# A change to a kernel

A Trainium2 kernel in raw Bass. Each change is traced through the code before it is run; then its result is given, and at the end why.

## The inputs

From the reference program:

~~~python
kernel_name = 'mk_gnn_ffn_d2_gnn_r16_ba2c1b'
~~~

The reference program's inputs, by name, type and shape:

~~~text
x: float32 [3125, 512]
src: int32 [50000]
dst: int32 [50000]
L0_gnn_Ws: float32 [8, 512, 64]
L0_gnn_Wb: float32 [8, 64]
L0_gnn_a_w: float32 [8, 128]
L0_gnn_a_b: float32 [8]
L0_ffn_Wr: float32 [512, 8]
L0_ffn_W1: float32 [8, 512, 128]
L0_ffn_b1: float32 [8, 128]
L0_ffn_W2: float32 [8, 128, 512]
L0_ffn_b2: float32 [8, 512]
L1_gnn_W_l: float32 [512, 512]
L1_gnn_W_r: float32 [512, 512]
L1_gnn_b: float32 [512]
L1_ffn_gate_w: float32 [64, 512]
L1_ffn_w1: float32 [64, 512, 256]
L1_ffn_w3: float32 [64, 512, 256]
L1_ffn_w2: float32 [64, 256, 512]
L1_ffn_sw1: float32 [512, 512]
L1_ffn_sw3: float32 [512, 512]
L1_ffn_sw2: float32 [512, 512]
~~~

## The kernel

This version passes the check below. Parts that the changes do not touch are left out, as marked.

~~~python
from contextlib import ExitStack
import numpy as np
import concourse.bass as bass
from concourse import mybir
ALU = mybir.AluOpType
ACT = mybir.ActivationFunctionType
AX = mybir.AxisListType
F32 = mybir.dt.float32
BF16 = mybir.dt.bfloat16
I32 = mybir.dt.int32
U32 = mybir.dt.uint32
ds = bass.ds
P = 128
N = 3125
D = 512
KT = D // P
NT = -(-N // P)
# ... lines 18 to 20 left out
H0 = 8
HD = D // H0
SUP = 2
NSUP = -(-E // (P * SUP))
# ... lines 25 to 27 left out
NIT = NSUP + NX
HC = HD + 1
RW = H0 * HC + 2
NI2 = NIT // 2
BIG = 1.0e30
# ... lines 33 to 35 left out
E1, F1, TOP, CAP1 = 64, 256, 2, 1024
# ... lines 37 to 66 left out
def wait(eng, sem, value):
    if not isinstance(value, int) or value > 0:
        eng.wait_ge(sem, value)
# ... lines 70 to 72 left out
    def __init__(self, eng, sem, base=0):
        self.eng, self.sem, self.base, self.n = eng, sem, base, 0
# ... lines 75 to 86 left out
    def sb(self, name, shape, dt=F32):
        return self.ctx.enter_context(self.nc.sbuf_tensor(f"{self.name}_{name}", shape, dt))
    def ps(self, name, shape, dt=F32):
        return self.ctx.enter_context(self.nc.psum_tensor(f"{self.name}_{name}", shape, dt))
    def sem(self, name):
        s = self.ctx.enter_context(self.nc.semaphore(f"{self.name}_{name}"))
        self.sems.append(s.num)
        return s
# ... lines 95 to 131 left out
        ch, vv = Chain(v, self.stat, n * 2), self.nc.vector
# ... lines 133 to 137 left out
        ch, vv = Chain(v, self.inv, n), self.nc.vector
# ... lines 139 to 146 left out
def build(nc, a, out):
# ... lines 148 to 161 left out
    with ExitStack() as top:
        sb = lambda name, shape, dt=F32: top.enter_context(nc.sbuf_tensor(name, shape, dt))
        K = Shared()
        K.ident = sb("ident", [P, P])
        K.iota = sb("iota", [P, P])
        K.ones = sb("ones", [P, P])
        K.part = sb("part", [P, 1])
        K.src = sb("src_of_item", [P, NIT * SUP], I32)
        K.rel = sb("rel_of_item", [P, NIT * SUP])
        K.blk = sb("blk_of_item", [1, NIT], I32)
        K.rdeg = sb("rdeg", [P, NT, 1])
        K.a3 = sb("a3", [P, NT, 3, H0], BF16)
        with nc.sbuf_tensor("acc", [P, NT, RW], F32) as acc:
            phase_first(nc, K, a, tab0, esrc, edst, reld, pend, pqd, acc)
            phase_gat(nc, K, tab0, reld, pend, pqd, acc)
            with nc.sbuf_tensor("logits0", [P, NT, E0], F32) as lg:
# ... lines 178 to 187 left out
        with nc.sbuf_tensor("own", [P, NT, D], F32) as own:
            with nc.sbuf_tensor("acc1", [P, NT, D], F32) as acc:
                phase_aggregate(nc, K, "g1", tab2, acc, a, own)
# ... lines 191 to 198 stand in the diff
    FX = 6
    HB = H0 // 2 * HC
    WHOLE = (NSUP - 1) * SUP * P
    assert 2 * NI2 == NIT and NI2 <= P
    with Phase(nc, "fi") as p:
# ... lines 204 to 211 left out
        xT = p.sb("xT", [P, 2, D])
        row = p.sb("row", [P, RB, RW])
        score = p.sb("score", [P, NT, H0])
        res = p.sb("res", [P, NT, H0])
# ... lines 216 to 225 left out
        nb = p.sb("nb", [NI2, 2])
        dup = p.sb("dup", [NI2, 2, 2])
        di = p.sb("di", [NI2, 2, ND, SUP * P], I32)
        df = p.sb("df", [NI2, 2, ND, SUP * P])
        relf = p.sb("relf", [NI2, 2, SUP * P])
        relb = p.sb("relb", [NI2, 2, SUP * P], BF16)
        pp = p.sb("pp", [NI2, 2, SUP, 4, P])
        psT = [p.ps(f"psT{u}", [P, D]) for u in range(2)]
        psS = [p.ps(f"psS{u}", [P, 2, D]) for u in range(2)]
        psX = p.ps("psX", [P, D])
        psY = p.ps("psY", [P, D])
        psL, psK = psX[0:NI2, 0:NSUP], psX[0:1, 256:256 + NIT]
# ... lines 238 to 243 stand in the diff
        lastb = p.sem("lastb")
        spread = p.sem("spread")
        levels = p.sem("levels")
        counted = p.sem("counted")
        blocks = p.sem("blocks")
        ech = p.sem("ech")
        got = p.gather_sem("got")
        reldone = p.sem("reldone")
        pens = p.sem("pens")
        pst = p.sem("pst")
        rst = p.sem("rst")
        cleared = p.sem("cleared")
        itemt = p.sem("itemt")
        blkread = p.sem("blkread")
        wch = p.sem("wch")
        wready = p.sem("wready")
        xl = [p.sem(f"xl{q}") for q in range(FX)]
        normed = p.sem("normed")
        turned = p.sem("turned")
        copied = p.sem("copied")
        projected = p.sem("projected")
        kept = p.sem("kept")
# ... lines 266 to 269 left out
        def _(g):
# ... lines 271 to 275 left out
            for j in range(3):
                nc.gpsimd.iota(ip[:, j, :], [[NI2, 2]], base=j - 1, channel_multiplier=1,
                               allow_small_or_imprecise_dtypes=True).then_inc(firsts, 1)
            nc.gpsimd.memset(K.ident[:], 0.0).then_inc(idz, 1)
            nc.gpsimd.iota(K.iota[:], [[1, P]], base=0, channel_multiplier=0,
                           allow_small_or_imprecise_dtypes=True).then_inc(consts, 1)
            nc.gpsimd.iota(K.part[:], [[0, 1]], base=0, channel_multiplier=1,
                           allow_small_or_imprecise_dtypes=True).then_inc(consts, 1)
            g.wait_ge(idz, 1)
            nc.gpsimd.affine_select(out=K.ident[:], in_=K.ident[:], compare_op=ALU.not_equal, fill=1.0,
                                    base=0, pattern=[[-1, P]], channel_multiplier=1).then_inc(consts, 1)
            g.wait_ge(counted, 1)
            for q in range(2):
# ... lines 289 to 304 stand in the diff
                m = n - 4
# ... lines 306 to 316 stand in the diff
                            for j, k, e in ((0, 1, P - 1), (1, 3, 0)):
                                s.dma_start(pqd[j, q * NI2 * SUP:(q + 1) * NI2 * SUP].rearrange("(p h) -> p h", h=SUP),
                                            pp[:, q, :, k, e]).then_inc(pst, 16)
# ... lines 320 to 324 left out
        def _(c):
# ... lines 326 to 328 left out
            for t, lo, src in ((edst[0], 1, 0), (edst[2], 0, 1)):
                c.dma_start(rows(flat(t)[lo:lo + WHOLE]), rows(a["dst"][src:src + WHOLE])).then_inc(edge, 16)
# ... lines 331 to 333 left out
            for t, lo, hi, v in ((esrc, E, ESLOT, 0), (edst[1], E, ESLOT, 1), (edst[0], 0, 1, 2), (edst[0], E + 1, ESLOT, 1),
                                 (edst[2], E - 1, ESLOT - 1, 1), (edst[2], ESLOT - 1, ESLOT, 2)):
                c.dma_start(flat(t)[lo:hi].unsqueeze(0), pad[:, v, 0:hi - lo]).then_inc(edge, 16)
# ... lines 337 to 343 left out
            for n in range(NT + 2):
# ... lines 345 to 347 left out
                if 0 <= m < NT:
                    c.wait_ge(ln.ready, m + 1)
                    wait(c, turned, m - 1)
# ... lines 351 to 353 left out
                if 0 <= m < NT:
# ... lines 355 to 357 left out
                    c.wait_ge(turned, m + 1)
                    wait(c, projected, m - 1)
                    nc.scalar.activation(xT[:, m % 2, :], psT[m % 2][:], ACT.Copy).then_inc(copied, 1)
        @b.tensor
        def _(t):
            tens = nc.tensor
            id2 = K.ident[0:NI2, 0:NI2]
            t.wait_ge(consts, 4)
            for n in range(NT + 1):
                if n < NT:
                    t.wait_ge(normed, n + 1)
                    wait(t, copied, n - 1)
                    for kt in range(KT):
# ... lines 371 to 379 stand in the diff
                    wait(t, kept, m - 1)
                    for kt in range(KT):
                        lhs = xT[:, m % 2, kt * P:(kt + 1) * P]
                        tens.matmul(psS[m % 2][:, 0, 0:HB], lhs, w[:, kt, 0:HB], start=(kt == 0), stop=(kt == KT - 1))
# ... lines 384 to 395 stand in the diff
                        for h in range(SUP):
                            cols = slice((q * SUP + h) * NI2, (q * SUP + h + 1) * NI2)
                            tens.transpose(psX[:, cols], df[:, q, 0, h * P:(h + 1) * P], id2)
                            ins = tens.transpose(psY[:, cols], relf[:, q, h * P:(h + 1) * P], id2)
                    ins.then_inc(itemt, 1)
        @b.vector
        def _(v):
            vv = nc.vector
            nc.vector.memset(K.ones[:], 1.0).then_inc(consts, 1)
# ... lines 405 to 408 left out
            def scores_of(kt):
                src = (w[:, kt, 0:H0 * HC].rearrange("p (h c) -> p h c", c=HC) if kt < KT else wb[:])[:, :, 0:HD]
                wc(vv.tensor_tensor(prod[:, kt % 2], src.unsqueeze(1).to_broadcast([P, 2, H0, HD]), halves, ALU.mult))
                own = w[:, kt, 0:H0 * HC].rearrange("p (h c) -> p h c", c=HC)[:, :, HD:HC] if kt < KT else wb[:, :, HD:HC]
# ... lines 413 to 429 stand in the diff
                        ch(vv.tensor_scalar(junk[:], psL, ip[:, j, q:q + 1], 0.0, ALU.is_lt, ALU.add,
                                            accum_out=cnt[:, j, q:q + 1]))
                vv.tensor_copy(cnti[:], cnt[:, 1]).then_inc(counted, 1)
                vv.tensor_tensor(bcol[:], ip[:, 1], cnt[:, 1], ALU.subtract).then_inc(counted, 1)
                v.wait_ge(counted, 2)
# ... lines 435 to 471 stand in the diff
                    ps_of = lambda t: t[:, q * SUP * NI2:(q + 1) * SUP * NI2].rearrange("p (h i) -> p i h", h=SUP)
# ... lines 473 to 481 stand in the diff
                m = n - 1
                if 0 <= m < NT:
                    ln.finish(v, m, m % 2, normed)
                m = n - 3
                if 0 <= m < NT:
                    v.wait_ge(projected, m + 1)
                    wait(v, st[m % RB], 16 * (m // RB))
# ... lines 489 to 504 stand in the diff
OR = 4
HA = 4
def phase_gat(nc, K, tab0, reld, pend, pqd, acc):
    NG = len(GI)
    TG = max(GI) * SUP
    HV = H0 - HA
    HW = RW // 2
    LEAD = max(GI) + 4
# ... lines 513 to 518 stand in the diff
            r = (GS[g] * SUP + j) % RING
            k = min(tiles(g) - j, RING - r)
# ... lines 521 to 523 left out
    with Phase(nc, "g0") as p:
        LV = 2 * H0 * TG + 2
        G = p.sb("G", [P, RING, RW])
        oh = p.sb("oh", [P, OR, SUP, P])
        ot = p.sb("ot", [P, 2, TG * P], BF16)
        pen = p.sb("pen", [P, 2, 4, P])
# ... lines 530 to 532 left out
        pqr = p.sb("pqr", [1, 2, NIT * SUP])
        z = p.sb("z", [P, TG, H0])
# ... lines 535 to 548 stand in the diff
        psP = [p.ps(f"psP{u}", [P, D]) for u in range(2)]
        psZ = psM[:, 0:P]
        psI = psM[:, P:P + 2]
        psC = psM[:, P + 8:3 * P + 10]
        psF = psD[:, 3 * P + 8:3 * P + 8 + H0]
# ... lines 554 to 564 left out
        fch = p.sem("fch")
        fb = p.sem("fb")
# ... lines 567 to 573 stand in the diff
        mch = p.sem("mch")
        dd = p.sem("dd")
# ... lines 576 to 578 left out
        ft = p.sem("ft")
        scl = p.sem("scl")
# ... lines 581 to 591 left out
        def _(s):
            s.dma_start(pqr[:], pqd.rearrange("d t -> (d t)").unsqueeze(0).rearrange("o (d t) -> o d t", d=2)).then_inc(rl, 16)
            for g in range(NG):
                u, T, t0 = g % 2, tiles(g), GS[g] * SUP
                wait(s, td, g - 1)
                s.dma_start(ot[:, u, 0:T * P], reld.rearrange("i e -> (i e)")[t0 * P:(t0 + T) * P]
                            .partition_broadcast(P)).then_inc(ol[u], 16)
                wait(s, dd, g - 1)
                for h in range(H0):
                    s.dma_start(pen[h * T:(h + 1) * T, u], pend[t0:t0 + T]).then_inc(pl[u], 16)
                s.wait_ge(start, 1)
                s.dma_start(heads(pq[:, vb(g), fwd(T)])[:, :, 1:T],
                            pqd[0:1, t0:t0 + T - 1].unsqueeze(1).to_broadcast([1, H0, T - 1])).then_inc(pl[u], 16)
                s.dma_start(heads(pq[:, vb(g), bwd(T)])[:, :, 0:T - 1],
                            pqd[1:2, t0 + 1:t0 + T].unsqueeze(1).to_broadcast([1, H0, T - 1])).then_inc(pl[u], 16)
# ... lines 607 to 614 left out
        def _(t):
            tens = nc.tensor
            def targets(g, i):
# ... lines 618 to 621 left out
                blk = t.value_load(K.blk[0:1, i:i + 1], min_val=0, max_val=NT - 1)
# ... lines 623 to 628 left out
            def turn_scores(g):
# ... lines 630 to 633 left out
                tens.transpose(psZ[0:n, :], zz[:, 0:n], K.ident[:]).then_inc(zt, 1)
            def turn_ends(g):
                n = H0 * tiles(g)
                t.wait_ge(fb, g + 1)
                tens.transpose(psC[0:1, 0:n], F[0:n, P - 1:P], K.ident[0:n, 0:n])
                tens.transpose(psC[0:1, P:P + n], B[0:n, 0:1], K.ident[0:n, 0:n]).then_inc(ct, 1)
            def turn_carries(g):
                T = tiles(g)
# ... lines 642 to 644 left out
                tens.transpose(psI[0:n, 0:1], C[:, fwd(T)], K.ident[0:1, 0:1])
                tens.transpose(psI[0:n, 1:2], C[:, bwd(T)], K.ident[0:1, 0:1]).then_inc(ci, 1)
            def turn_weights(g):
# ... lines 648 to 663 stand in the diff
                    for h in range(SUP):
                        ins = tens.matmul(psA[u][:, f, 0:HW], oh[:, n % OR, h, :], G[:, r + h, f * HW:(f + 1) * HW],
# ... lines 666 to 668 left out
            for i in range(GS[0], GS[1]):
# ... lines 670 to 673 left out
            turn_weights(0)
            for i in range(GS[1], GS[2]):
# ... lines 676 to 688 stand in the diff
                    k = n - max(GS[g] - LEAD, GS[g - 1] - 4)
                    if 0 <= k < GI[g] // 2:
                        targets(g, GS[g] + 2 * k)
                        targets(g, GS[g] + 2 * k + 1)
        @b.scalar
        def _(c):
            sc = nc.scalar
            def weights(g):
                T = tiles(g)
                n = H0 * T
                if g:
                    c.wait_ge(dmd, g)
                    wait(c, ft, g - 1)
                    sc.activation(fx[:], dm[:], ACT.Exp).then_inc(fxd, 1)
# ... lines 703 to 708 stand in the diff
                                        psP[g % 2][:, 0:n].rearrange("p (h t) -> p t h", h=H0)[:, o:o + k, :], ACT.Copy)
                ins.then_inc(pc, 1)
            def scale(n):
                for h in range(SUP):
                    r = (n * SUP + h) % RING
                    for hd in range(HV, H0):
                        x = G[:, r, hd * HC:hd * HC + HD]
# ... lines 716 to 725 stand in the diff
        @b.vector
        def _(v):
            vv = nc.vector
            kz, kf, kc, km = Chain(v, zch), Chain(v, fch), Chain(v, cch), Chain(v, mch)
            vv.memset(V[:], -BIG)
            vv.memset(neg[:], -1.0)
            vv.memset(pq[:], -BIG).then_inc(start, 1)
            v.wait_ge(start, 1)
            def scores(g):
                T = tiles(g)
                n = H0 * T
                v.wait_ge(td, g + 1)
                wait(v, ft, g - 1)
# ... lines 739 to 741 left out
                v.wait_ge(gs[g % 3], 16 * sum(tiles(j) for j in range(g % 3, g + 1, 3)))
# ... lines 743 to 750 left out
            def scans(g):
# ... lines 752 to 755 left out
                vv.tensor_tensor_scan(B[0:n, ::-1], pen[0:n, u, 2, ::-1], F[0:n, ::-1], -BIG, ALU.add, ALU.max).then_inc(fb, 1)
            def carries(g):
                T, w_, t0 = tiles(g), vb(g), GS[g] * SUP
# ... lines 759 to 764 left out
                vv.tensor_tensor_scan(C[:, fwd(T)], pq[:, w_, fwd(T)], V[:, w_, fwd(T)], -BIG, ALU.add, ALU.max)
                vv.tensor_tensor_scan(C[:, bwd(T)][:, ::-1], pq[:, w_, bwd(T)][:, ::-1], V[:, w_, bwd(T)][:, ::-1],
                                      -BIG, ALU.add, ALU.max).then_inc(cr, 1)
# ... lines 768 to 770 left out
                if g:
                    came = heads(V[:, w_, fwd(T)])[:, :, 0]
                    kc(vv.scalar_tensor_tensor(mn[:], heads(C[:, bwd(T)])[:, :, 0], pqr[:, 1, t0:t0 + 1], firsts[:, :, 0],
                                               ALU.add, ALU.max))
# ... lines 775 to 792 stand in the diff
                r = n * SUP % RING
                wait(v, summed, n - OR + 1)
                vv.tensor_tensor(oh[:, n % OR], K.iota[:].unsqueeze(1).to_broadcast([P, SUP, P]),
                                 K.rel[:, n * SUP:(n + 1) * SUP].unsqueeze(2).to_broadcast([P, SUP, P]), ALU.is_equal)
                if n in GS:
                    v.wait_ge(pc, GS.index(n) + 1)
                g = next(g for g in range(NG) if GS[g] <= n < GS[g + 1])
                j = (n - GS[g]) * SUP
                w = psP[g % 2][:, 0:H0 * tiles(g)].rearrange("p (h t) -> p t h", h=H0)[:, j:j + SUP, 0:HV]
                x = G[:, r:r + SUP, 0:HV * HC].rearrange("p t (h c) -> p t h c", c=HC)[:, :, :, 0:HD]
                vv.tensor_tensor(x, x, w.unsqueeze(3).to_broadcast([P, SUP, HV, HD]), ALU.mult).then_inc(ready, 1)
            def add(n):
                u = n % 2
                blk = v.value_load(K.blk[0:1, n:n + 1], min_val=0, max_val=NT - 1)
                wait(v, added, n)
                if n and n in GS:
# ... lines 809 to 812 left out
                    v.wait_ge(ft, g)
                    vv.tensor_tensor(x, x, psF.unsqueeze(2).to_broadcast([P, H0, HC]), ALU.mult).then_inc(scl, 1)
                    v.wait_ge(scl, g)
                v.wait_ge(summed, n + 1)
                a1 = acc[:, ds(blk, 1), :].rearrange("p o (f c) -> p (o f) c", f=2)
                vv.tensor_tensor(a1, a1, psA[u][:, :, 0:HW], ALU.add).then_inc(added, 1)
            def turned_onehots(g):
                u, n = g % 2, tiles(g) * P
                v.wait_ge(ol[u], 16 * (g // 2) + 16)
                vv.tensor_scalar(ot[:, u, 0:n], ot[:, u, 0:n], K.part[:], None, ALU.is_equal).then_inc(od, 1)
# ... lines 823 to 825 left out
            turned_onehots(1)
            carries(0)
# ... lines 828 to 840 stand in the diff
                for g in range(2, NG):
                    if n == max(GS[g] - LEAD, GS[g - 1] - 4):
# ... lines 843 to 846 left out
GQ = 10
OB = 5
def phase_aggregate(nc, K, name, table, acc, a, own):
    with Phase(nc, name) as p:
        G = p.sb("G", [P, GQ, SUP, D])
        oh = p.sb("oh", [P, OB, SUP, P])
        psA = [p.ps(f"psA{u}", [P, D]) for u in range(2)]
        got = [p.gather_sem(f"got{q}") for q in range(GQ)]
# ... lines 855 to 864 left out
        wl = p.sem("wl")
        xl = [p.sem(f"xl{u}") for u in range(2)]
        turned = p.sem("turned")
        copied = p.sem("copied")
        prod = p.sem("prod")
        kept = p.sem("kept")
# ... lines 871 to 895 left out
        def _(g):
            for n in range(NIT):
                q = n % GQ
                wait(g, summed, n - GQ + 1)
                for h in range(SUP):
                    j = n * SUP + h
                    g.indirect_dma_start(G[:, q, h, :], None, table,
                                         bass.IndirectOffsetOnAxis(K.src[:, j:j + 1], 0)).then_inc(got[q], 16)
        @b.sync
        def _(s):
            s.dma_start(wr[:], a["L1_gnn_W_r"].rearrange("(k p) d -> p k d", p=P)).then_inc(wl, 16)
            s.dma_start(bb[:], a["L1_gnn_b"].partition_broadcast(P)).then_inc(wl, 16)
            def turn(k):
                for i, tile, half, u in owns(k):
                    wait(s, turned, i - 1)
# ... lines 911 to 915 left out
        def _(c):
            def turn(k):
                for i, tile, half, u in owns(k):
                    c.wait_ge(turned, i + 1)
                    wait(c, prod, i - 1)
                    nc.scalar.activation(xrT[:, u, :], psU[u][:], ACT.Copy).then_inc(copied, 1)
# ... lines 922 to 925 left out
        def _(t):
            def item(n, k, q):
                u = q % 2
                t.wait_ge(ready, n + 1)
                t.wait_ge(got[q], k * 32 + 32)
# ... lines 931 to 934 left out
            def between(k, q):
                for i, tile, half, u in owns(k):
                    if q == (5, 1)[u]:
# ... lines 938 to 942 left out
                        ins.then_inc(turned, 1)
                    if q == (7, 3)[u]:
                        t.wait_ge(copied, i + 1)
                        wait(t, kept, i - 1)
# ... lines 947 to 950 left out
            t.wait_ge(wl, 32)
            quads(t, item, ((OWN_TURNS, None),), between)
        @b.vector
        def _(v):
            vv = nc.vector
            vv.memset(acc[:], 0.0).then_inc(zero, 1)
# ... lines 957 to 962 left out
            def add(n, k, q):
                u = q % 2
                blk = v.value_load(K.blk[0:1, ds(n, 1)], min_val=0, max_val=NT - 1)
# ... lines 966 to 990 left out
def phase_attend(nc, K, a, acc, xmid, tab1, lg):
    with Phase(nc, "at") as p:
# ... lines 993 to 1001 left out
        wl = p.sem("wl")
# ... lines 1003 to 1005 left out
        turned = p.sem("turned")
# ... lines 1007 to 1015 left out
        def _(s):
            s.dma_start(wr[:], a["L0_ffn_Wr"].rearrange("(kt p) e -> p kt e", p=P)).then_inc(wl, 16)
            def step(n, k, q):
# ... lines 1019 to 1021 left out
                m, km, qm = back(n, k, q, 3, XB)
# ... lines 1023 to 1029 left out
        def _(c):
            def step(n, k, q):
# ... lines 1032 to 1034 left out
                m, km, qm = back(n, k, q, 1, XB)
                um = qm % 2
# ... lines 1037 to 1053 left out
        def _(t):
            t.wait_ge(wl, 16)
            def step(n, k, q):
# ... lines 1057 to 1063 left out
                m, um = n - 1, 1 - u
# ... lines 1065 to 1073 left out
        def _(v):
# ... lines 1075 to 1081 left out
            def step(n, k, q):
# ... lines 1083 to 1099 left out
                m, um = n - 4, u
# ... lines 1101 to 1110 left out
        sb = lambda name, shape, dt=F32: self.ctx.enter_context(self.nc.sbuf_tensor(f"ew_{name}", shape, dt))
# ... lines 1112 to 1128 left out
def phase_route0(nc, K, lg, tab1, sid, a, ew):
# ... lines 1130 to 1133 left out
    S = 16
    with Phase(nc, "r0") as p:
# ... lines 1136 to 1146 left out
        up = p.sb("up", [P, E0], I32)
# ... lines 1148 to 1307 left out
def phase_experts0(nc, K, a, tab1, sid, xmid, ew):
# ... lines 1309 to 1312 left out
    with Phase(nc, "e0") as p:
# ... lines 1314 to 1316 left out
        xT = p.sb("xT", [P, 2, KT, CAP0])
# ... lines 1318 to 1323 left out
        hd = p.sem("hd"); act = p.sem("act"); yd = p.sem("yd"); yb = p.sem("yb"); yr = p.sem("yr"); sca = p.gather_sem("sca")
# ... lines 1325 to 1438 left out
def phase_sage(nc, K, a, acc, own, xmid, tab3, ys, s13, s2, top, tix):
    XB = 4
# ... lines 1441 to 1453 left out
    with Phase(nc, "sg") as p:
# ... lines 1455 to 1460 left out
        xT = p.sb("xT", [P, 2, KT, P])
        h = p.sb("h", [P, 2, D])
        sg = p.sb("sg", [P, 2, D])
# ... lines 1464 to 1473 left out
        wl = p.sem("wl")
# ... lines 1475 to 1483 left out
        turned = p.sem("turned")
        cop = p.sem("cop")
        prod = p.sem("prod")
        hs = p.sem("hs")
        sgd = p.sem("sgd")
# ... lines 1489 to 1658 left out
NW = 4
FT = F1 // P
def phase_moe(nc, K, a, xmid, tab3, xsh, ys, xnT, s13, s2, top, tix, out):
# ... lines 1662 to 1665 left out
    XB = 4
# ... lines 1667 to 1670 left out
    with Phase(nc, "mo") as p:
# ... lines 1672 to 1683 left out
        eX, eH, eU, eY = psA, psB, psY, psR
        with ExitStack() as r1:
            rb = lambda name, shape, dt=F32: r1.enter_context(nc.sbuf_tensor(f"mo_{name}", shape, dt))
# ... lines 1687 to 1689 left out
            oh = rb("oh", [P, TOP, NT, E1], BF16)
# ... lines 1691 to 1720 left out
        xT = p.sb("xT", [P, 2, KT, P])
        sg = p.sb("sg", [P, 2, F1])
        hh = p.sb("hh", [P, 2, F1])
# ... lines 1724 to 1750 left out
        got = [p.gather_sem(f"got{q}") for q in range(NW)]
        wl = [p.sem(f"wl{q}") for q in range(NW)]
        vl = [p.sem(f"vl{q}") for q in range(NW)]
        st = [p.sem(f"st{q}") for q in range(NW)]
        turned = p.sem("turned")
        cop = p.sem("cop")
        up = p.sem("up")
        sgd = p.sem("sgd")
        hd = p.sem("hd")
        ht = p.sem("ht")
        hc = p.sem("hc")
# ... lines 1762 to 1772 left out
        def prev(n, k, q, j):
            return n - j, k + (q - j) // NW, (q - j) % NW
        def n_ok(n, q, j):
            if ended[0]:
                return q < j
            return not isinstance(n, int) or n >= j
# ... lines 1779 to 1792 left out
        def up_load(s, n, k, q, e):
            wait(s, up, n - NW + 1)
            for j, nm in enumerate(("L1_ffn_w1", "L1_ffn_w3")):
                s.dma_start(w13[:, q, :, j * F1:(j + 1) * F1],
                            a[nm][ds(e, 1)].rearrange("o (k p) f -> p (o k) f", p=P)).then_inc(wl[q], 16)
# ... lines 1798 to 1836 left out
        def _(q_):
# ... lines 1838 to 1841 left out
            def gather(n):
                wait(q_, turned, n - NW + 1)
                q_.indirect_dma_start(g[:, n % NW, :], None, tab3,
                                      bass.IndirectOffsetOnAxis(slot[:, n:n + 1], 0)).then_inc(got[n % NW], 16)
# ... lines 1846 to 1860 left out
        def shared_up(t, j, f):
            tiles = groups[j]
# ... lines 1863 to 1880 left out
        def _(t):
# ... lines 1882 to 1890 left out
            def overs():
                t.wait_ge(oqd, 1)
                tens.matmul(psR[1][0:1, 0:P], oq[:], K.ident[:], start=True, stop=True).then_inc(ovd, 1)
# ... lines 1894 to 1899 left out
            def turn():
                t.wait_ge(idd, 1)
                tens.transpose(psR[1][:, 0:NI1], idf[:], K.ident[0:NI1, 0:NI1]).then_inc(idt, 1)
# ... lines 1903 to 1910 left out
            shared_down(t, G1 - 1)
            t.wait_ge(routed, 1)
# ... lines 1913 to 1918 stand in the diff
                    t.wait_ge(cop, m + 1)
                    t.wait_ge(wl[qm], km * 32 + 32)
                    wait(t, hd, m - 1)
                    for kt in range(KT):
                        ins = tens.matmul(eH[um][:], xT[:, um, kt, :], w13[:, qm, kt, :],
                                          start=(kt == 0), stop=(kt == KT - 1))
# ... lines 1925 to 1942 stand in the diff
                    wait(t, yc, m - 1)
                    for c in range(FT):
                        ins = tens.matmul(eY[um][:], hT[:, um, c, :], w2[:, qm, c, :], start=(c == 0), stop=(c == FT - 1))
# ... lines 1946 to 1954 left out
        def _(c_):
            def shared_act(c):
                w_ = len(groups[c // KT]) * P
                c_.wait_ge(ab, c + 1)
                wait(c_, shd, c - 1)
                nc.scalar.activation(ssg[:, c % 2, 0:w_], psA[c % 2][:, 0:w_], ACT.Sigmoid).then_inc(ssd, 1)
            for c in range(G1 * KT):
# ... lines 1962 to 1972 stand in the diff
                    c_.wait_ge(ht, m + 1)
# ... lines 1974 to 1984 stand in the diff
                    c_.dma_start(ys[ds(m * P, P), :], y[:, qm, :]).then_inc(st[qm], 16)
            nt = run(c_, 3, step)
            shared_act(G1 * KT)
            for q in range(NW):
                c_.wait_ge(st[q], nt * 16 + 16)
            nc.scalar.activation(fin[:], K.part[0:1, :], ACT.Copy).then_inc(allst, 1)
# ... lines 1991 to 1993 left out
        def _(v):
# ... lines 1995 to 2022 left out
            vv.tensor_tensor(both[:], oh[:, 0], oh[:, 1], ALU.add).then_inc(bothd, 1)
# ... lines 2024 to 2093 left out
            lo = qf[:, 1].rearrange("p t k -> p (t k)")
# ... lines 2095 to 2126 left out
            def step(n, k, q):
                m, km, qm = prev(n, k, q, 1)
                um = qm % 2
# ... lines 2130 to 2135 left out
                m, km, qm = prev(n, k, q, 2)
                um = qm % 2
# ... lines 2138 to 2188 left out
~~~

## The check

Each version is built for the chip and then run in the instruction-level simulator with its race detector on. The run must end, and the outputs must be finite and agree with the reference within bounds. A version can fail by a data race, a semaphore race, a deadlock, NaN or inf, wrong values, a read of memory that it has not written, or a refusal by the build. The simulator fills memory that was never written with NaN and refuses most reads of bytes that still belong to an earlier tile.

## Change 1, to the kernel above

~~~diff
--- before.py
+++ after.py
@@ -191,8 +191,10 @@
                 phase_sage(nc, K, a, acc, own, xmid, tab3, ys, s13, s2, best, tix)
             phase_moe(nc, K, a, xmid, tab3, xsh, ys, own, s13, s2, best, tix, out)
 XB = 4
-EDGE_AT = 5
+EDGE_AT = 6
 READY_AT = 3
+CL = 2
+LATE = 2
 def phase_first(nc, K, a, tab0, esrc, edst, reld, pend, pqd, acc):
     ND = 4
     RB = 3
@@ -238,6 +240,8 @@
         consts = p.sem("consts")
         idz = p.sem("idz")
         wl = p.sem("wl")
+        wk = [p.sem(f"wk{kt}") for kt in range(KT)]
+        awl = p.sem("awl")
         padr = p.sem("padr")
         edge = p.sem("edge")
         firsts = p.sem("firsts")
@@ -289,16 +293,14 @@
                 for j, t in enumerate((esrc, edst[0], edst[1], edst[2])):
                     g.indirect_dma_start(di[:, q, j, :], None, t,
                                          bass.IndirectOffsetOnAxis(cnti[:, q:q + 1], 0)).then_inc(got, 16)
-            nc.gpsimd.memset(acc[:], 0.0).then_inc(cleared, 1)
-            g.wait_ge(cleared, 1)
             g.wait_ge(got, 2 * ND * 16)
         @b.sync
         def _(s):
             s.dma_start(aw[:].rearrange("p h d -> p (h d)"),
-                        a["L0_gnn_a_w"].rearrange("h d -> (h d)").partition_broadcast(P)).then_inc(wl, 16)
+                        a["L0_gnn_a_w"].rearrange("h d -> (h d)").partition_broadcast(P)).then_inc(awl, 16)
             for kt in range(KT):
                 s.dma_start(w[:, kt, 0:H0 * HC].rearrange("p (h c) -> p h c", c=HC)[:, :, 0:HD],
-                            a["L0_gnn_Ws"][:, kt * P:(kt + 1) * P, :].rearrange("h p d -> p h d")).then_inc(wl, 16)
+                            a["L0_gnn_Ws"][:, kt * P:(kt + 1) * P, :].rearrange("h p d -> p h d")).then_inc(wk[kt], 16)
             s.dma_start(wb[:, :, 0:HD], a["L0_gnn_Wb"].partition_broadcast(P)).then_inc(wl, 16)
             s.dma_start(ab[:], a["L0_gnn_a_b"].partition_broadcast(P)).then_inc(wl, 16)
             for n in range(NT + 4):
@@ -306,11 +308,12 @@
                 if 0 <= m < NT:
                     s.wait_ge(kept, m + 1)
                     s.dma_start(tab0[m * P:(m + 1) * P, :], row[:, m % RB, :]).then_inc(st[m % RB], 16)
-                if n == EDGE_AT + 1:
+                if n == EDGE_AT + 6:
                     s.wait_ge(reldone, 1)
                     s.dma_start(reld.rearrange("(q p) e -> p q e", q=2), relb[:]).then_inc(rst, 16)
-                    s.wait_ge(pens, 1)
-                    for q in range(2):
+                for q in range(2):
+                    if n == EDGE_AT + 9 + 2 * q:
+                        s.wait_ge(pens, q + 1)
                         s.dma_start(pend[q * NI2 * SUP:(q + 1) * NI2 * SUP].rearrange("(p h) j e -> p (h j e)", h=SUP),
                                     pp[:, q].rearrange("p h j e -> p (h j e)")).then_inc(pst, 16)
                         with nc.allow_non_contiguous_dma(reason="one word per tile"):
@@ -371,9 +374,10 @@
                         ins = tens.transpose(psT[n % 2][:, kt * P:(kt + 1) * P], xn[:, n % 2, kt * P:(kt + 1) * P], K.ident[:])
                     ins.then_inc(turned, 1)
                 if n == 1:
+                    t.wait_ge(wready, 1)
+                if n == 2:
                     t.wait_ge(spread, 1)
                     tens.matmul(psL, K.ones[0:1, 0:NI2], b0f[:], start=True, stop=True).then_inc(levels, 1)
-                    t.wait_ge(wready, 1)
                 m = n - 1
                 if 0 <= m < NT:
                     t.wait_ge(copied, m + 1)
@@ -384,12 +388,12 @@
                         ins = tens.matmul(psS[m % 2][:, 1, 0:HB + H0], lhs, w[:, kt, HB:2 * HB + H0],
                                           start=(kt == 0), stop=(kt == KT - 1))
                     ins.then_inc(projected, 1)
-                if n == 2:
+                if n == 4:
                     t.wait_ge(counted, 2)
                     for q in range(2):
                         ins = tens.matmul(psK[:, q * NI2:(q + 1) * NI2], bcol[:, q:q + 1], id2, start=True, stop=True)
                     ins.then_inc(blocks, 1)
-                if n == EDGE_AT + 2:
+                if n == EDGE_AT + 4:
                     t.wait_ge(reldone, 1)
                     t.wait_ge(blkread, 1)
                     for q in range(2):
@@ -413,17 +417,16 @@
                 dst = w[:, kt, H0 * HC:H0 * HC + H0] if kt < KT else cst[:]
                 vv.tensor_reduce(own, prod[:, kt % 2, 0], AX.X, ALU.add)
                 return vv.tensor_reduce(dst, prod[:, kt % 2, 1], AX.X, ALU.add)
-            def columns():
-                v.wait_ge(wl, 16 * (KT + 3))
-                scores_of(0)
-                scores_of(1)
+            def columns(kt):
+                v.wait_ge(wk[kt], 16)
+                return scores_of(kt)
+            def levels_of():
                 v.wait_ge(lastb, 16)
                 v.wait_ge(firsts, 4)
                 ch(vv.tensor_single_scalar(b0i[:], b0i[:], 7, ALU.arith_shift_right))
                 ch(vv.tensor_copy(b0f[:], b0i[:]))
                 vv.scalar_tensor_tensor(b0f[:], b0f[:], float(NT - 1), srow[:], ALU.min, ALU.add).then_inc(spread, 1)
-                scores_of(2)
-                scores_of(3).then_inc(wready, 1)
+            def counts():
                 v.wait_ge(levels, 1)
                 for j in range(3):
                     for q in range(2):
@@ -435,37 +438,52 @@
                 vv.tensor_scalar(nb[:], bcol[:], -float(P), None, ALU.mult)
                 ch(vv.tensor_tensor(dup[:, 0], cnt[:, 0], cnt[:, 1], ALU.is_equal))
                 ch(vv.tensor_tensor(dup[:, 1], cnt[:, 1], cnt[:, 2], ALU.is_equal))
+            def biases():
+                v.wait_ge(wl, 32)
                 wc(scores_of(KT))
                 wc(vv.tensor_tensor(cst[:], cst[:], ab[:], ALU.add))
                 wc(vv.memset(row[:, :, H0 * HC:H0 * HC + 1], 1.0))
-            def edges():
-                v.wait_ge(got, 2 * ND * 16)
-                ch(vv.tensor_copy(df[:], di[:]))
-                for q in range(2):
-                    ins = vv.tensor_scalar(relf[:, q], df[:, q, 2], nb[:, q:q + 1], None, ALU.add)
-                ch(ins)
-                vv.tensor_copy(relb[:], relf[:]).then_inc(reldone, 1)
-                for q in range(2):
-                    for k, j in ((0, 1), (2, 3)):
-                        ins = vv.tensor_tensor(pp[:, q, :, k, :], df[:, q, 2].rearrange("p (h e) -> p h e", h=SUP),
-                                               df[:, q, j].rearrange("p (h e) -> p h e", h=SUP), ALU.not_equal)
-                ch(ins)
-                for q in range(2):
-                    vv.tensor_tensor(pp[:, q, 0, 0, 0:1], pp[:, q, 0, 0, 0:1], dup[:, 0, q:q + 1], ALU.max)
-                    ins = vv.tensor_tensor(pp[:, q, SUP - 1, 2, P - 1:P], pp[:, q, SUP - 1, 2, P - 1:P], dup[:, 1, q:q + 1],
-                                           ALU.max)
-                ch(ins)
-                for q in range(2):
-                    ins = vv.tensor_scalar(pp[:, q, :, 0::2, :], pp[:, q, :, 0::2, :], -BIG, None, ALU.mult)
-                ch(ins)
-                for q in range(2):
+            def edges(part):
+                if part == 0:
+                    v.wait_ge(got, 2 * ND * 16)
+                    ch(vv.tensor_copy(df[:], di[:]))
+                if part == 1:
+                    for q in range(2):
+                        ins = vv.tensor_scalar(relf[:, q], df[:, q, 2], nb[:, q:q + 1], None, ALU.add)
+                    ch(ins)
+                    vv.tensor_copy(relb[:], relf[:]).then_inc(reldone, 1)
+                    v.wait_ge(blocks, 1)
+                    vv.tensor_copy(K.blk[:], psK).then_inc(blkread, 1)
+                if part == 2:
+                    for q in range(2):
+                        for k, j in ((0, 1), (2, 3)):
+                            ins = vv.tensor_tensor(pp[:, q, :, k, :], df[:, q, 2].rearrange("p (h e) -> p h e", h=SUP),
+                                                   df[:, q, j].rearrange("p (h e) -> p h e", h=SUP), ALU.not_equal)
+                    ch(ins)
+                if part == 3:
+                    for q in range(2):
+                        vv.tensor_tensor(pp[:, q, 0, 0, 0:1], pp[:, q, 0, 0, 0:1], dup[:, 0, q:q + 1], ALU.max)
+                        ins = vv.tensor_tensor(pp[:, q, SUP - 1, 2, P - 1:P], pp[:, q, SUP - 1, 2, P - 1:P],
+                                               dup[:, 1, q:q + 1], ALU.max)
+                    ch(ins)
+                    for q in range(2):
+                        ins = vv.tensor_scalar(pp[:, q, :, 0::2, :], pp[:, q, :, 0::2, :], -BIG, None, ALU.mult)
+                    ch(ins)
+                if part in (4, 5):
+                    q = part - 4
                     for h in range(SUP):
                         f, r = pp[:, q, h, 0, :], pp[:, q, h, 2, ::-1]
                         vv.tensor_tensor_scan(pp[:, q, h, 1, :], f, f, 0.0, ALU.add, ALU.min)
                         ins = vv.tensor_tensor_scan(pp[:, q, h, 3, ::-1], r, r, 0.0, ALU.add, ALU.min)
-                ins.then_inc(pens, 1)
-                v.wait_ge(blocks, 1)
-                vv.tensor_copy(K.blk[:], psK).then_inc(blkread, 1)
+                    ins.then_inc(pens, 1)
+            def spread_scores(lo, hi):
+                v.wait_ge(kept, hi)
+                s_, r_ = score[:, lo:hi, :], res[:, lo:hi, :]
+                ch(vv.tensor_copy(K.a3[:, lo:hi, 0, :], s_))
+                ch(vv.tensor_tensor(r_, s_, K.a3[:, lo:hi, 0, :], ALU.subtract))
+                ch(vv.tensor_copy(K.a3[:, lo:hi, 1, :], r_))
+                ch(vv.tensor_tensor(r_, r_, K.a3[:, lo:hi, 1, :], ALU.subtract))
+                ch(vv.tensor_copy(K.a3[:, lo:hi, 2, :], r_))
             def items():
                 v.wait_ge(itemt, 1)
                 for q in range(2):
@@ -473,9 +491,17 @@
                     to = slice(q * SUP * NI2, (q + 1) * SUP * NI2)
                     vv.tensor_copy(K.src[:, to].rearrange("p (i h) -> p i h", h=SUP), ps_of(psX))
                     vv.tensor_copy(K.rel[:, to].rearrange("p (i h) -> p i h", h=SUP), ps_of(psY))
+            v.wait_ge(awl, 16)
+            columns(0)
+            columns(1)
             for n in range(NT + 3):
                 if n == READY_AT:
-                    columns()
+                    columns(2)
+                    columns(3).then_inc(wready, 1)
+                    levels_of()
+                    biases()
+                if n == READY_AT + 1:
+                    counts()
                 if n < NT:
                     v.wait_ge(xl[n % FX], (n // FX) * 16 + 16)
                     ln.stats(v, n, n % 2, xt[:, n % FX, :])
@@ -489,16 +515,18 @@
                     vv.tensor_tensor(row[:, m % RB, 0:H0 * HC].rearrange("p (g c) -> p g c", g=2), psS[m % 2][:, :, 0:HB],
                                      wb[:].rearrange("p (g h) c -> p g (h c)", g=2), ALU.add)
                     vv.tensor_tensor(score[:, m, :], psS[m % 2][:, 1, HB:HB + H0], cst[:], ALU.add).then_inc(kept, 1)
-                if n == EDGE_AT:
-                    edges()
-                if n == EDGE_AT + 3:
+                if EDGE_AT <= n < EDGE_AT + 6:
+                    edges(n - EDGE_AT)
+                if n == EDGE_AT + 6:
                     items()
-            v.wait_ge(kept, NT)
-            ch(vv.tensor_copy(K.a3[:, :, 0, :], score[:]))
-            ch(vv.tensor_tensor(res[:], score[:], K.a3[:, :, 0, :], ALU.subtract))
-            ch(vv.tensor_copy(K.a3[:, :, 1, :], res[:]))
-            ch(vv.tensor_tensor(res[:], res[:], K.a3[:, :, 1, :], ALU.subtract))
-            ch(vv.tensor_copy(K.a3[:, :, 2, :], res[:]))
+                if n >= EDGE_AT + 7:
+                    lo = (n - EDGE_AT - 7) * CL
+                    ins = vv.memset(acc[:, lo:min(lo + CL, NT), :], 0.0) if lo < NT else None
+                if n == NT + 2 - LATE:
+                    spread_scores(0, NT - LATE)
+            spread_scores(NT - LATE, NT)
+            vv.memset(acc[:, NT - 1:NT, :], 0.0).then_inc(cleared, 1)
+            v.wait_ge(cleared, 1)
 GI = (4,) + (8,) * 26 + (4, 4)
 GS = tuple(sum(GI[:j]) for j in range(len(GI) + 1))
 RING = 40
@@ -513,6 +541,8 @@
     assert GS[-1] == NIT and RING % SUP == 0 and TG * H0 == P
     def tiles(g):
         return GI[g] * SUP
+    def step_of(g, k):
+        return GS[g] - 6 + k if GI[g - 1] == max(GI) else min(GS[g] - 3 + k, GS[g] - 1)
     def runs(g):
         j, out = 0, []
         while j < tiles(g):
@@ -535,14 +565,12 @@
         zz = p.sb("zz", [P, P])
         F = p.sb("F", [P, P])
         B = p.sb("B", [P, P])
-        cin = p.sb("cin", [P, 2])
         df = p.sb("df", [P, P])
         pT = p.sb("pT", [P, P])
         mn = p.sb("mn", [1, H0])
         dm = p.sb("dm", [1, H0])
         fx = p.sb("fx", [1, H0])
         neg = p.sb("neg", [1, H0])
-        ohf = p.sb("ohf", [1, 2, P])
         psA = [p.ps(f"psA{u}", [P, 2, D]) for u in range(2)]
         psD = p.ps("psD", [P, D])
         psM = p.ps("psM", [P, D])
@@ -567,7 +595,6 @@
         ct = p.sem("ct")
         cch = p.sem("cch")
         cr = p.sem("cr")
-        ohd = p.sem("ohd")
         dmd = p.sem("dmd")
         fxd = p.sem("fxd")
         ci = p.sem("ci")
@@ -648,16 +675,18 @@
                 n = H0 * tiles(g)
                 t.wait_ge(pe, g + 1)
                 tens.transpose(psP[g % 2][:, 0:n], pT[0:n, :], K.ident[0:n, 0:n]).then_inc(pt, 1)
-                if g:
-                    t.wait_ge(fxd, g)
-                    t.wait_ge(ohd, g)
-                    wait(t, scl, g - 1)
-                    tens.matmul(psF, K.ones[0:1, :], K.ones[0:1, 0:H0], start=True, stop=False)
-                    tens.matmul(psF, ohf[:, g % 2, :], fx[:], start=False, stop=False)
-                    tens.matmul(psF, ohf[:, g % 2, :], neg[:], start=False, stop=True).then_inc(ft, 1)
+            def factors(g):
+                n = GS[g]
+                t.wait_ge(fxd, g)
+                wait(t, scl, g - 1)
+                tens.matmul(psF, K.ones[0:1, :], K.ones[0:1, 0:H0], start=True, stop=False)
+                tens.matmul(psF, oh[0:1, n % OR, 0, :], fx[:], start=False, stop=False)
+                tens.matmul(psF, oh[0:1, n % OR, 0, :], neg[:], start=False, stop=True).then_inc(ft, 1)
             def item(n):
                 u, r = n % 2, n * SUP % RING
                 t.wait_ge(ready, n + 1)
+                if n and n in GS:
+                    factors(GS.index(n))
                 t.wait_ge(scaled, n + 1)
                 wait(t, added, n - 1)
                 for f in range(2):
@@ -676,13 +705,13 @@
                 targets(1, i)
             for n in range(NIT):
                 for g in range(1, NG):
-                    if n == GS[g] - 4:
+                    if n == step_of(g, 0):
                         turn_scores(g)
-                    if n == GS[g] - 3:
+                    if n == step_of(g, 1):
                         turn_ends(g)
-                    if n == GS[g] - 2:
+                    if n == step_of(g, 2):
                         turn_carries(g)
-                    if n == GS[g] - 1:
+                    if n == min(step_of(g, 4), GS[g] - 1):
                         turn_weights(g)
                 item(n)
                 for g in range(2, NG):
@@ -703,6 +732,8 @@
                 c.wait_ge(dd, g + 1)
                 wait(c, pt, g)
                 sc.activation(pT[0:n, :], df[0:n, :], ACT.Exp).then_inc(pe, 1)
+            def hand_out(g):
+                n = H0 * tiles(g)
                 c.wait_ge(pt, g + 1)
                 for r, o, k in runs(g):
                     ins = sc.activation(G[:, r:r + k, 0:H0 * HC].rearrange("p t (h c) -> p t h c", c=HC)[:, :, :, HD],
@@ -716,10 +747,13 @@
                         ins = sc.activation(x, x, ACT.Copy, scale=G[:, r, hd * HC + HD:(hd + 1) * HC])
                 ins.then_inc(scaled, 1)
             weights(0)
+            hand_out(0)
             for n in range(NIT):
                 for g in range(NG):
-                    if g and n == GS[g] - 1:
+                    if g and n == min(step_of(g, 4), GS[g] - 1):
                         weights(g)
+                    if g and n == min(step_of(g, 5), GS[g] - 1):
+                        hand_out(g)
                     if n == GS[g]:
                         c.wait_ge(pc, g + 1)
                 scale(n)
@@ -775,18 +809,14 @@
                     kc(vv.tensor_tensor(mn[:], mn[:], came, ALU.max))
                     wait(v, fxd, g - 1)
                     vv.tensor_tensor(dm[:], came, mn[:], ALU.subtract).then_inc(dmd, 1)
-                    wait(v, ft, g - 2)
-                    vv.tensor_scalar(ohf[:, g % 2, :], K.iota[0:1, :], K.rel[0:1, t0:t0 + 1], None,
-                                     ALU.is_equal).then_inc(ohd, 1)
                 if g + 1 < NG:
                     kc(vv.scalar_tensor_tensor(heads(V[:, vb(g + 1), fwd(tiles(g + 1))])[:, :, 0], heads(C[:, fwd(T)])[:, :, T - 1],
                                                pqr[:, 0, t0 + T - 1:t0 + T], lasts[:, :, T - 1], ALU.add, ALU.max))
             def merge(g):
                 u, n = g % 2, H0 * tiles(g)
                 v.wait_ge(ci, g + 1)
-                km(vv.tensor_copy(cin[0:n, :], psI[0:n, :]))
-                km(vv.scalar_tensor_tensor(B[0:n, :], pen[0:n, u, 1, :], cin[0:n, 0:1], B[0:n, :], ALU.add, ALU.max))
-                km(vv.scalar_tensor_tensor(B[0:n, :], pen[0:n, u, 3, :], cin[0:n, 1:2], B[0:n, :], ALU.add, ALU.max))
+                km(vv.scalar_tensor_tensor(B[0:n, :], pen[0:n, u, 1, :], psI[0:n, 0:1], B[0:n, :], ALU.add, ALU.max))
+                km(vv.scalar_tensor_tensor(B[0:n, :], pen[0:n, u, 3, :], psI[0:n, 1:2], B[0:n, :], ALU.add, ALU.max))
                 wait(v, pe, g)
                 vv.tensor_tensor(df[0:n, :], psZ[0:n, :], B[0:n, :], ALU.subtract).then_inc(dd, 1)
             def prep(n):
@@ -828,13 +858,13 @@
             merge(0)
             for n in range(NIT + 2):
                 for g in range(1, NG):
-                    if n == GS[g] - 4:
+                    if n == step_of(g, 0):
                         scores(g)
-                    if n == GS[g] - 3:
+                    if n == step_of(g, 1):
                         scans(g)
-                    if n == GS[g] - 2:
+                    if n == step_of(g, 2):
                         carries(g)
-                    if n == GS[g] - 1:
+                    if n == step_of(g, 3):
                         merge(g)
                 if n < NIT:
                     prep(n)
@@ -1913,6 +1943,20 @@
             t.wait_ge(zd, NSH)
             def step(n, k, q):
                 u = q % 2
+                if n_ok(n, q, 0):
+                    t.wait_ge(got[q], k * 16 + 16)
+                    wait(t, cop, n - 1)
+                    for kt in range(KT):
+                        ins = tens.transpose(eX[u][:, kt * P:(kt + 1) * P], g[:, q, kt * P:(kt + 1) * P], K.ident[:])
+                    ins.then_inc(turned, 1)
+                m, km, qm = prev(n, k, q, 2)
+                um = qm % 2
+                if n_ok(n, q, 2):
+                    t.wait_ge(hd, m + 1)
+                    wait(t, hc, m - 1)
+                    for c in range(FT):
+                        ins = tens.transpose(eU[um][:, c * P:(c + 1) * P], hh[:, um, c * P:(c + 1) * P], K.ident[:])
+                    ins.then_inc(ht, 1)
                 m, km, qm = prev(n, k, q, 1)
                 if n_ok(n, q, 1):
                     um = qm % 2
@@ -1925,18 +1969,6 @@
                     ins.then_inc(up, 1)
                 m, km, qm = prev(n, k, q, 2)
                 um = qm % 2
-                if n_ok(n, q, 2):
-                    t.wait_ge(hd, m + 1)
-                    wait(t, hc, m - 1)
-                    for c in range(FT):
-                        ins = tens.transpose(eU[um][:, c * P:(c + 1) * P], hh[:, um, c * P:(c + 1) * P], K.ident[:])
-                    ins.then_inc(ht, 1)
-                if n_ok(n, q, 0):
-                    t.wait_ge(got[q], k * 16 + 16)
-                    wait(t, cop, n - 1)
-                    for kt in range(KT):
-                        ins = tens.transpose(eX[u][:, kt * P:(kt + 1) * P], g[:, q, kt * P:(kt + 1) * P], K.ident[:])
-                    ins.then_inc(turned, 1)
                 if n_ok(n, q, 2):
                     t.wait_ge(hc, m + 1)
                     t.wait_ge(vl[qm], km * 16 + 16)
@@ -1962,11 +1994,11 @@
                 shared_act(c)
             c_.wait_ge(routed, 1)
             def step(n, k, q):
-                m, km, qm = prev(n, k, q, 1)
-                um = qm % 2
-                if n_ok(n, q, 1):
-                    c_.wait_ge(up, m + 1)
-                    nc.scalar.activation(sg[:, um, :], eH[um][:, 0:F1], ACT.Sigmoid).then_inc(sgd, 1)
+                if n_ok(n, q, 0):
+                    u = q % 2
+                    c_.wait_ge(turned, n + 1)
+                    wait(c_, up, n - 1)
+                    nc.scalar.activation(xT[:, u], eX[u][:].rearrange("p (k t) -> p k t", k=KT), ACT.Copy).then_inc(cop, 1)
                 m, km, qm = prev(n, k, q, 2)
                 um = qm % 2
                 if n_ok(n, q, 2):
@@ -1974,11 +2006,11 @@
                     wait(c_, yd, m - 1)
                     nc.scalar.activation(hT[:, um], eU[um][:, 0:F1].rearrange("p (c t) -> p c t", t=P),
                                          ACT.Copy).then_inc(hc, 1)
-                if n_ok(n, q, 0):
-                    u = q % 2
-                    c_.wait_ge(turned, n + 1)
-                    wait(c_, up, n - 1)
-                    nc.scalar.activation(xT[:, u], eX[u][:].rearrange("p (k t) -> p k t", k=KT), ACT.Copy).then_inc(cop, 1)
+                m, km, qm = prev(n, k, q, 1)
+                um = qm % 2
+                if n_ok(n, q, 1):
+                    c_.wait_ge(up, m + 1)
+                    nc.scalar.activation(sg[:, um, :], eH[um][:, 0:F1], ACT.Sigmoid).then_inc(sgd, 1)
                 m, km, qm = prev(n, k, q, 3)
                 if n_ok(n, q, 3):
                     c_.wait_ge(yc, m + 1)
~~~

### Trace

1. Hunks in order.
 - EDGE_AT becomes 6; CL and LATE are new.
 - `wk[kt]` and `awl` take over part of `wl`.
 - The GpSimd memset of `acc` goes.
 - Sync stores `reld` at n=12 and each half of `pend`/`pqd` at n=15 and n=17, under `pens`.
 - PE moves `wready`, `psL`, `psK` and the item transposes.
 - Vector splits `columns`, `counts`, `biases` and `edges`, adds `spread_scores`, and clears `acc` in slices.
 - `phase_gat` gets `step_of`; `cin`, `ohf` and `ohd` go; `factors` moves into `item`; `hand_out` leaves `weights`; `merge` reads `psI` as a scalar.
 - `phase_moe` reorders PE and ACT steps.

2. Do the split load counts add up? The old wait was 16*(KT+3): aw, KT slices, wb, ab. Now `awl` reaches 16, each `wk[kt]` 16 and `wl` 32, and the waits are `awl, 16`, `wk[kt], 16` and `wl, 32`. PE reads `w` after `wready`, which Vector increments only after all four `wk` waits. `cst`, `wb` and the ones column of `row` are set in `biases()` at n=3, ahead of their first use at m=0. Each load has its own wait.

3. Can PE and Vector lock at the start? PE n=1 waits `wready`, from Vector n=3. Vector before that needs only loads and the norm steps of tiles 0 and 1. PE n=2 needs normed 3 (Vector n=3) and `spread` (Vector n=3), then increments `levels`; `counts()` takes it at n=4. PE n=4 needs normed 5 (Vector n=5) and counted 2, then increments `blocks`; Vector takes it at n=7. PE n=10 needs reldone and blkread, both from n=7; `items()` at n=12 takes itemt, for which PE needs normed 11, from Vector n=11. Every wait points to an earlier trip.

4. `psL`, `psK` and the item columns share `psX`. The `psK` matmuls wait counted 2, which follows the Vector reads of `psL`. The item transposes wait `blkread`, after the `psK` read. No engine pair meets in that bank.

5. The `edges` parts: 0 ends in `ch` on `df`; 1 writes `relf`, chained, then `relb`; 2 and 3 end in `ch`. Part 4 scans pp[:,0] and part 5 pp[:,1], each incrementing `pens`. Sync at n=15 waits pens 1 and reads pp[:,0]; at n=17 it waits 2 and reads pp[:,1]. Three `pst` increments per q, as before.

6. Is `acc` wholly cleared? lo=(n-13)*2: n=13 gives 0:2, n=24 gives 22:24, n=25 gives 24:25, n=26 gives 26 and is skipped. The last tile is cleared again, same engine and value, with `cleared` waited. No printed line of this phase reads `acc` otherwise. Scores: at n=25, m=22 has issued kept 23, so `spread_scores(0, 23)` can proceed; the tail waits 25. Both `a3` ranges are covered.

7. `merge` passes `psI[0:n, 0:1]` as scalar beside SBUF tensors `pen` and `B`. By the Trainium skill's PSUM page, one PSUM tensor input is allowed and pointer scalars do not count; all operands start at partition 0, so no quadrant differs. `ci` orders the write before both reads, and PE rewrites `psI` only after the next `cr`, later on Vector.

8. `ohf` held iota == rel[0, t0]. Now `oh[0:1, n % OR, 0, :]` with n=GS[g] is iota == rel[0, n*SUP], and n*SUP is t0. PE waits ready n+1 first; prep(n+4) rewrites the slot after summed n+1. Same values, F32, partition 0.

9. `step_of` numbers. g=1: GI[0]=4, GS=4, steps 1,2,3,3,3,3. g=2: GS=12, steps 6,7,8,9,10,11. g=27: 206 to 211. g=28: GS=216, steps 213,214,215,215.
 Does `scores(28)` waiting ft 27 lock? ft 27 comes from item(212), which needs ready 213 from Vector n=212 and fxd 27 from ACT at 210. It is available at 213. g=2: scores at Vector n=6 waits ft 1, from item(4), with scaled 5 reachable.
 Last group at 215: carries, turn_carries, merge, weights, turn_weights and hand_out follow one another before item(215).

10. `psP[g%2]` is written at GS[g]-2; its earlier readers are group g-2, whose items are finished. `hand_out(g)` waits pt, and prep(GS[g]) waits pc, so the two readers of that bank do not meet. `fx` is rewritten after ft g-1, and `dm` after fxd g-1.

11. `psD` holds the target scores and `psF`. PE issues targets(g+1) over GS[g]-4 to GS[g]-1 for full groups; scores(g) at GS[g]-6 precedes them, through turn_scores(g) on PE. Exception g=2: its start is max(0, 0)=0, after item(0), while scores(1) moved from n=0 to n=1. Formerly turn_scores(1) stood before item(0) on PE and ordered this. Does targets(2, ·) overwrite scores unread by scores(1)? Only a wait in `targets` orders it now, and lines 618 to 621 and 623 to 628 are left out. If a wait is there, Vector reaches scores(1) at n=1 without needing PE beyond td 2, so no lock results. The printed lines neither show the wait nor its absence.

12. `factors(g)` against `psD` readers: scores(g) waits ft g-1, and factors(g) follows ready GS[g]+1, after scores(g) on Vector. add(GS[g]) reads psF after ft g. For an interior g, targets(g+2) starts after item(GS[g]+4), which needs added GS[g]+3, past that read. Ordered.

13. `phase_moe` step n: PE turns n (cop n-1), turns hh of n-2 (hd n-1, from step n-1), projects n-1 (cop n), then down n-2 (hc n-1). ACT copies n (turned n+1, up n-1), then hT of n-2, then sigmoid n-1 (up n). ACT matches PE's new order: turned, ht, up. `sg[um]` reuse still hangs on PE's hd m-1 before `up`. No cycle.

14. Weighing: phases fi and mo close, and the value change in `factors` is exact. The riskiest access is the write of targets(2, ·) to `psD` before scores(1), whose closing line would lie in the unprinted part of `targets`. A missing wait would show as a race on PSUM. No printed line establishes a failure, so a pass is forecast with that reservation.

Verdict before the run: it passes the check (chance of passing: 66 in 100).

### Result

The version passed the check. It also gave the right result on a Trainium2 chip.

## Why change 1 passed

A near version failed with a data race:

~~~text
RaceCondition: Single-core race (core 0)
READ(fi_wb) without proper synchronization with prior op WRITE(fi_wb) that updates fi_wl to 16, but this READ only waited on fi_wl >= 0. The prior op is SDMA packets on HWDGE queue of SP (qSPDynamicHW) engines 0,1,2,3,4,5,6,7,8,9,10,11,12,13,14,15 (#5 on engine 0).
Prior Instruction I-99 :  SP DMACopy out=[dt.float32@fi_wb_set:[[520, 128], [65, 8], [1, 64]]] in=[dt.float32@in_L0_gnn_Wb_set:[[0, 128], [64, 8], [1, 64]]] queue=qSPDynamicHW mode=Copy oob_is_err=True cce_op=AluOpType.bypass single_packet=False ant_dge_precooked=True  update:S[fi_wl]+=16
[cut]
~~~

From that version to this one:

~~~diff
--- before.py
+++ after.py
@@ -439,4 +439,5 @@
                 ch(vv.tensor_tensor(dup[:, 0], cnt[:, 0], cnt[:, 1], ALU.is_equal))
                 ch(vv.tensor_tensor(dup[:, 1], cnt[:, 1], cnt[:, 2], ALU.is_equal))
+            def biases():
                 v.wait_ge(wl, 32)
                 wc(scores_of(KT))
@@ -499,4 +500,5 @@
                     columns(3).then_inc(wready, 1)
                     levels_of()
+                    biases()
                 if n == READY_AT + 1:
                     counts()
@@ -541,6 +543,5 @@
         return GI[g] * SUP
     def step_of(g, k):
-        early = 2 if g and GI[g - 1] == max(GI) else 0
-        return GS[g] - 4 + k - early
+        return GS[g] - 6 + k if GI[g - 1] == max(GI) else min(GS[g] - 3 + k, GS[g] - 1)
     def runs(g):
         j, out = 0, []
~~~

`biases()` is where it could most easily break. The change splits the old single wait `v.wait_ge(wl, 16 * (KT + 3))` into `awl`, `wk[kt]` and `v.wait_ge(wl, 32)`. Vector first reads the biases in trip n=3: there m = n - 3 is 0 and the `row` addition takes `wb[:]`, followed by the `score` addition of `cst[:]`.

In the passing version `biases()` is called under `if n == READY_AT:`, with READY_AT = 3, earlier in that same trip. Two loads, `wb` and `ab`, raise `wl` by 16 each, so 32 means both have landed. That sum follows from the code, and the Trainium skill's DMA page says the full increment marks landed data. `biases()` also makes `cst`, the last column of `wb` and the ones column of `row`.

In the near version these lines were the tail of `counts()`, called only at `READY_AT + 1`, trip 4. Nothing on Vector had then waited on `wl` at trip 3. The message says this: a READ of `fi_wb` that "only waited on fi_wl >= 0" after the SP load I-99. The reader is cut off; likely it is the `row` addition for m=0. The new `def biases():` and its call at READY_AT remove the fault. The `step_of` lines concern another phase.

The trace in hindsight. The forecast was right. Step 2 decided it: it placed `biases()` at n=3, "ahead of their first use at m=0", which is what the near version lacked.

False steps:
- Step 2, "Each load has its own wait": `wb` and `ab` share `v.wait_ge(wl, 32)`.
- Step 3, "Every wait points to an earlier trip": by its own numbers PE n=1 waits on Vector n=3.
- Step 10, "`psP[g%2]` is written at GS[g]-2": for g=1 and g=28 it is GS[g]-1, trips 3 and 215.

Step 11 rested on left-out lines of `targets` and `turn_scores`; the clean run reports no race on `psD`, though which line orders it stays unseen. Step 7's claim about `cr` also rests on left-out lines. Step 14 ranked that `psD` write as riskiest and not the `wb` read.

To carry over. When one wait that covers several loads is split and its parts move to different trips of a software-pipelined loop, find the first trip that reads each loaded buffer and check that its wait, or a wait for a signal that another engine increments after it (as with `wready`), is issued earlier on that engine, a same-trip call included.
